# A change to a kernel

A Trainium2 kernel in Tile for eight cores. Each change is traced through the code before it is run; then its result is given, and at the end why.

## The inputs

From the reference program:

~~~python
kernel_name = 'mk_seq_preln_d1_jaxref_r8_70b7c2'
~~~

The reference program's inputs, by name, type and shape, before any split over the cores:

~~~text
L0_attn_x: bfloat16 [2, 1024, 256]
L0_attn_w_in: bfloat16 [1024, 256]
L0_attn_w_out: bfloat16 [256, 512]
L0_attn_conv_w: bfloat16 [512, 1, 4]
L0_attn_conv_b: bfloat16 [512]
L0_attn_D: bfloat16 [512]
L0_ffn_wq: bfloat16 [256, 2048]
L0_ffn_bq: bfloat16 [2048]
L0_ffn_wk: bfloat16 [256, 2048]
L0_ffn_bk: bfloat16 [2048]
L0_ffn_wv: bfloat16 [256, 2048]
L0_ffn_bv: bfloat16 [2048]
L0_ffn_wo: bfloat16 [2048, 256]
L0_ffn_bo: bfloat16 [256]
L0_ffn_ln1_w: bfloat16 [256]
L0_ffn_ln1_b: bfloat16 [256]
L0_ffn_ln2_w: bfloat16 [256]
L0_ffn_ln2_b: bfloat16 [256]
L0_ffn_w_gate: bfloat16 [256, 4]
L0_ffn_we1: bfloat16 [4, 256, 256]
L0_ffn_be1: bfloat16 [4, 256]
L0_ffn_we2: bfloat16 [4, 256, 256]
L0_ffn_be2: bfloat16 [4, 256]
~~~

## The kernel

This version passes the check below. Lines that stand in the diff are not repeated here, as marked.

~~~python
import numpy as np
from concourse import bass, mybir
ALL = ("core_a", "core_b", "hbm")
F32 = mybir.dt.float32
F16 = mybir.dt.float16
BF = mybir.dt.bfloat16
ACT = mybir.ActivationFunctionType
OP = mybir.AluOpType
AX = mybir.AxisListType
GROUPS = [list(range(8))]
SCALE = 128 ** -0.5
# ... lines 12 to 18 stand in the diff
        "L0_ffn_bq": (ALL,),
        "L0_ffn_bk": (ALL,),
        "L0_ffn_bv": (ALL,),
        "L0_ffn_wo": (ALL, None),
    }
def rope_tables():
    inv = 1.0 / 10000.0 ** (np.arange(0, 128, 2, dtype=np.float64) / 128)
    f = inv[:, None] * np.arange(1024)[None, :]
    cos = np.concatenate([np.cos(f), np.cos(f)], 0)
    sin = np.concatenate([-np.sin(f), np.sin(f)], 0)
    return np.stack([cos, sin], 1).astype(np.float16)
def kernel(tc, ins, outs):
    nc = tc.nc
    A = lambda n: ins["L0_attn_" + n][:]
    G = lambda n: ins["L0_ffn_" + n][:]
    out = outs[0][:]
    V, S, P, T, Y = nc.vector, nc.scalar, nc.gpsimd, nc.tensor, nc.sync
    rope_d = nc.inline_tensor(rope_tables(), name="rope_tab")
    with (
        tc.sbuf_pool(name="cst", bufs=1) as cst,
        tc.sbuf_pool(name="wk", bufs=2) as wk,
        tc.psum_pool(name="ps", bufs=2) as ps,
        nc.allow_non_contiguous_dma(reason="small per-channel vectors"),
# ... lines 42 to 87 stand in the diff
        Y.dma_start(out=wg[:], in_=G("w_gate").rearrange("(p k) e -> p k e", k=2))
        onesb = ct([128, 128], BF, "onesb")
        P.memset(onesb[:], 1.0)
        idb = ct([128, 128], BF, "idb")
        P.affine_select(out=idb[:], in_=onesb[:], pattern=[[1, 128]], compare_op=OP.is_equal, fill=0.0,
# ... lines 93 to 403 stand in the diff
~~~

## The check

Each version is built for the chip and then run in the instruction-level simulator with its race detector on. The run must end, and the outputs must be finite and agree with the reference within bounds. A version can fail by a data race, a semaphore race, a deadlock, NaN or inf, wrong values, a read of memory that it has not written, or a refusal by the build. The simulator fills memory that was never written with NaN and refuses most reads of bytes that still belong to an earlier tile. Tile gives a tile its slot at its first write; tiles of one tag take their slots in the order in which the code first writes them, while other ready work may be reordered; a deadlock over slots is found when the kernel is built.

## Change 1, to the kernel above

~~~diff
--- before.py
+++ after.py
@@ -12,7 +12,6 @@
 EPS = 1e-5
 def input_shard_spec():
     return {
-        "L0_attn_x": ("core_a", None, None),
         "L0_ffn_wq": (None, ALL),
         "L0_ffn_wk": (None, ALL),
         "L0_ffn_wv": (None, ALL),
@@ -42,46 +41,55 @@
     ):
         def ct(shape, dt, name):
             return cst.tile(shape, dt, name=name)
+        def wt(shape, dt, name):
+            return wk.tile(shape, dt, name=name)
         pid = Y.partition_id()
-        rq = pid % 4
-        xt = ct([128, 3, 256], BF, "xt")
-        V.memset(xt[:, 2, :], 0.0)
         x = A("x")
-        Y.dma_start(out=xt[:, 0:2, :], in_=x[0, bass.ds(rq * 256, 256), :].rearrange("(t p) c -> p t c", p=128))
-        Y.dma_start(out=xt[0:4, 2, :], in_=x[0, bass.ds(((rq + 3) % 4) * 256 + 252, 4), :], cond=rq > 0,
-                    bounds_check=mybir.BoundsCheck.skip_entire_dma if hasattr(mybir, "BoundsCheck") else None)
+        xt = ct([128, 2, 256], BF, "xt")
+        Y.dma_start(out=xt[:], in_=x[:, bass.ds(pid * 128, 128), :].rearrange("b p c -> p b c"))
+        xh = ct([8, 256], BF, "xh")
+        V.memset(xh[:], 0.0)
+        for b in range(2):
+            Y.dma_start(out=xh[4 * b:4 * b + 4, :], in_=x[b, bass.ds(((pid + 7) % 8) * 128 + 124, 4), :], cond=pid > 0)
+        cb = ct([128, 4, 5], BF, "cb")
         win = ct([128, 2, 4, 256], BF, "win")
-        S.dma_start(out=win[:], in_=A("w_in").rearrange("(two p j) c -> p two j c", two=2, j=4))
+        S.dma_start(out=win[:, 0], in_=A("w_in")[0:512].rearrange("(p j) c -> p j c", j=4))
+        S.dma_start(out=cb[:, :, 0:4], in_=A("conv_w").rearrange("(p j) o t -> p j (o t)", j=4))
+        S.dma_start(out=cb[:, :, 4], in_=A("conv_b").rearrange("(p j) -> p j", j=4))
+        S.dma_start(out=win[:, 1], in_=A("w_in")[512:1024].rearrange("(p j) c -> p j c", j=4))
         wout = ct([128, 2, 512], BF, "wout")
         S.dma_start(out=wout[:], in_=A("w_out").rearrange("(cc p) d -> p cc d", p=128))
-        cw = ct([128, 4, 4], BF, "cw")
-        Y.dma_start(out=cw[:], in_=A("conv_w").rearrange("(p j) o t -> p j (o t)", j=4))
-        vb = ct([128, 24], BF, "vb")
-        Y.dma_start(out=vb[:, 0:4], in_=A("conv_b").rearrange("(p j) -> p j", j=4))
-        Y.dma_start(out=vb[:, 4:8], in_=A("D").rearrange("(p j) -> p j", j=4))
-        for i, n in enumerate(["ln1_w", "ln1_b", "ln2_w", "ln2_b"]):
-            Y.dma_start(out=vb[:, 8 + 2 * i:10 + 2 * i], in_=G(n).rearrange("(p k) -> p k", k=2))
-        Y.dma_start(out=vb[:, 16:18], in_=G("bq").rearrange("(h p) -> p h", p=128))
-        Y.dma_start(out=vb[:, 18:20], in_=G("bk").rearrange("(h p) -> p h", p=128))
-        be1b = ct([128, 4, 2], BF, "be1b")
-        Y.dma_start(out=be1b[:], in_=G("be1").rearrange("e (p k) -> p e k", k=2))
+        vd = ct([128, 4], BF, "vd")
+        Y.dma_start(out=vd[:], in_=A("D").rearrange("(p j) -> p j", j=4))
+        ln1 = ct([128, 2, 2], BF, "ln1")
+        Y.dma_start(out=ln1[:, 0, :], in_=G("ln1_w").rearrange("(p k) -> p k", k=2))
+        Y.dma_start(out=ln1[:, 1, :], in_=G("ln1_b").rearrange("(p k) -> p k", k=2))
         wq = ct([128, 2, 256], BF, "wq")
         wk_ = ct([128, 2, 256], BF, "wk_")
         wv = ct([128, 2, 256], BF, "wv")
         wo = ct([128, 2, 256], BF, "wo")
-        for t, n in ((wq, "wq"), (wk_, "wk"), (wv, "wv")):
-            S.dma_start(out=t[:], in_=G(n).rearrange("(p k) n -> p k n", k=2))
-        rope = ct([128, 2, 1024], F16, "rope")
-        S.dma_start(out=rope[:], in_=rope_d[:])
-        S.dma_start(out=wo[:], in_=G("wo").rearrange("(h p) c -> p h c", p=128))
+        Y.dma_start(out=wq[:], in_=G("wq").rearrange("(p k) n -> p k n", k=2))
+        Y.dma_start(out=wk_[:], in_=G("wk").rearrange("(p k) n -> p k n", k=2))
+        bqk = ct([128, 2, 2], BF, "bqk")
+        Y.dma_start(out=bqk[:, 0, :], in_=G("bq").rearrange("(h p) -> p h", p=128))
+        Y.dma_start(out=bqk[:, 1, :], in_=G("bk").rearrange("(h p) -> p h", p=128))
+        Y.dma_start(out=wv[:], in_=G("wv").rearrange("(p k) n -> p k n", k=2))
         bvb = ct([128, 256], BF, "bvb")
         Y.dma_start(out=bvb[:], in_=G("bv").unsqueeze(0).to_broadcast([128, 256]))
+        rope = ct([128, 2, 1024], F16, "rope")
+        Y.dma_start(out=rope[:], in_=rope_d[:])
         bob = ct([128, 256], BF, "bob")
         Y.dma_start(out=bob[:], in_=G("bo").unsqueeze(0).to_broadcast([128, 256]))
+        Y.dma_start(out=wo[:], in_=G("wo").rearrange("(h p) c -> p h c", p=128))
+        ln2 = ct([128, 2, 2], BF, "ln2")
+        Y.dma_start(out=ln2[:, 0, :], in_=G("ln2_w").rearrange("(p k) -> p k", k=2))
+        Y.dma_start(out=ln2[:, 1, :], in_=G("ln2_b").rearrange("(p k) -> p k", k=2))
         we1 = ct([128, 4, 2, 256], BF, "we1")
         Y.dma_start(out=we1[:], in_=G("we1").rearrange("e (p k) i -> p e k i", k=2))
         we2 = ct([128, 4, 2, 256], BF, "we2")
         Y.dma_start(out=we2[:], in_=G("we2").rearrange("e (p k) d -> p e k d", k=2))
+        be1 = ct([1, 1024], BF, "be1")
+        Y.dma_start(out=be1[:], in_=G("be1").rearrange("e d -> (e d)").unsqueeze(0))
         be2 = ct([1, 1024], BF, "be2")
         Y.dma_start(out=be2[:], in_=G("be2").rearrange("e d -> (e d)").unsqueeze(0))
         wg = ct([128, 2, 4], BF, "wg")
@@ -93,311 +101,399 @@
                         base=0, channel_multiplier=-1)
         idh = ct([128, 128], F16, "idh")
         P.tensor_copy(idh[:], idb[:])
+        nh = ct([128, 2], F32, "nh")
+        P.memset(nh[:], -0.5)
         zf = ct([128, 128], F32, "zf")
         P.memset(zf[:], 0.0)
+        v1 = ct([128, 2, 8, 2, 130], F16, "v1")
+        def rstd(dst, var, n):
+            P.scalar_tensor_tensor(dst, var, EPS, nh[0:dst.shape[0], 0:n], op0=OP.add, op1=OP.pow)
+        def layernorm(dst, src, np_, tag):
+            st = wt([128, 6], F32, "st" + tag)
+            mv = wt([128, 2], F32, "mv" + tag)
+            rs = wt([128, 1], F32, "rs" + tag)
+            V.bn_stats(st[0:np_], src)
+            V.bn_aggr(mv[0:np_], st[0:np_])
+            rstd(rs[0:np_], mv[0:np_, 1:2], 1)
+            V.tensor_scalar(dst, src, mv[0:np_, 0:1], rs[0:np_], op0=OP.subtract, op1=OP.mult)
+        xn = ct([128, 2, 256], F16, "xn")
+        xhn = ct([8, 256], F16, "xhn")
+        layernorm(xn[:, 0, :], xt[:, 0, :], 128, "x")
+        layernorm(xhn[:], xh[:], 8, "h")
+        layernorm(xn[:, 1, :], xt[:, 1, :], 128, "x")
+        winT = ct([128, 2, 8, 128], BF, "winT")
+        for two in range(2):
+            for k in range(2):
+                wp = ps.tile([128, 4, 128], BF, name="wp", tag="s")
+                for j in range(4):
+                    T.transpose(wp[:, j, :], win[:, two, j, k::2], idb[:])
+                S.copy(winT[:, k, two * 4:two * 4 + 4, :], wp[:])
+        dgm = ct([128, 4, 5, 128], BF, "dgm")
+        for j in range(4):
+            (V if j < 2 else P).tensor_tensor(
+                dgm[:, j], idb[:].unsqueeze(1).to_broadcast([128, 5, 128]),
+                cb[:, j, :].unsqueeze(2).to_broadcast([128, 5, 128]), op=OP.mult)
+        vdf = ct([128, 4], F32, "vdf")
+        V.tensor_copy(vdf[:], vd[:])
+        woutT = ct([128, 4, 256], F16, "woutT")
+        wp2 = ps.tile([128, 4, 256], BF, name="wp2", tag="s")
+        for j in range(4):
+            for cc in range(2):
+                T.transpose(wp2[:, j, cc * 128:cc * 128 + 128], wout[:, cc, j::4], idb[:])
+        for j in range(4):
+            S.activation(woutT[:, j, :], wp2[:, j, :], ACT.Copy, scale=vdf[:, j:j + 1])
+        l1f = ct([128, 2, 2], F32, "l1f")
+        V.tensor_copy(l1f[:], ln1[:])
+        xnT = ct([128, 2, 2, 132], F16, "xnT")
+        x1 = ct([128, 2, 256], F32, "x1")
+        xq = ct([128, 2, 256], F32, "xq")
+        every = [ct([128, 8, 256], F16, "every%d" % b) for b in range(2)]
+        def stage_a(b):
+            if b == 0:
+                xnT_ps = ps.tile([128, 2, 136], F16, name="xnT_ps", tag="o")
+                for k in range(2):
+                    T.transpose(xnT_ps[:, k, 0:128], xn[:, b, k::2], idh[:])
+                for k in range(2):
+                    T.transpose(xnT_ps[:, k, 128:136], xhn[:, k::2], idh[0:8, 0:8])
+                V.tensor_copy(xnT[:, 0, :, 4:132], xnT_ps[:, :, 0:128])
+                for bb in range(2):
+                    V.tensor_copy(xnT[:, bb, :, 0:4], xnT_ps[:, :, 128 + 4 * bb:132 + 4 * bb])
+            else:
+                xnT_ps = ps.tile([128, 2, 128], F16, name="xnT_ps1", tag="o")
+                for k in range(2):
+                    T.transpose(xnT_ps[:, k, :], xn[:, b, k::2], idh[:])
+                V.tensor_copy(xnT[:, 1, :, 4:132], xnT_ps[:])
+            xi16 = wt([128, 4, 132], F16, "xi16")
+            for jp in range(2):
+                xi = ps.tile([128, 2, 132], F32, name="xi", tag="p")
+                for u in range(2):
+                    for k in range(2):
+                        T.matmul(xi[:, u, :], lhsT=winT[:, k, 2 * jp + u, :], rhs=xnT[:, b, k, :], start=k == 0, stop=k == 1)
+                V.tensor_copy(xi16[:, 2 * jp:2 * jp + 2, :], xi[:])
+            gt = ps.tile([128, 4, 128], F32, name="gt", tag="s")
+            for j in range(4):
+                for k in range(2):
+                    T.matmul(gt[:, j, :], lhsT=winT[:, k, 4 + j, :], rhs=xnT[:, b, k, 4:132], start=k == 0, stop=k == 1)
+            sg = wt([128, 4, 128], F16, "sg")
+            S.activation(sg[:], gt[:], ACT.Silu)
+            cv = ps.tile([128, 4, 128], F32, name="cv", tag="s")
+            for j in range(4):
+                for t in range(4):
+                    T.matmul(cv[:, j, :], lhsT=dgm[:, j, t, :], rhs=xi16[:, j, 1 + t:129 + t], start=t == 0, stop=False)
+                T.matmul(cv[:, j, :], lhsT=dgm[:, j, 4, :], rhs=onesb[:], start=False, stop=True)
+            sx = wt([128, 4, 128], F16, "sx")
+            hA = wt([128, 4, 128], F16, "hA")
+            y_ps = ps.tile([128, 256], F32, name="y_ps", tag="o")
+            for jp in range(2):
+                js = slice(2 * jp, 2 * jp + 2)
+                S.activation(sx[:, js], cv[:, js], ACT.Silu)
+                V.tensor_tensor(hA[:, js], sx[:, js], sg[:, js], op=OP.mult)
+                for j in (2 * jp, 2 * jp + 1):
+                    T.matmul(y_ps[:], lhsT=hA[:, j, :], rhs=woutT[:, j, :], start=j == 0, stop=j == 3)
+            V.tensor_tensor(x1[:, b, :], y_ps[:], xt[:, b, :], op=OP.add)
+            st1 = wt([128, 6], F32, "st1")
+            mv1 = wt([128, 2], F32, "mv1")
+            V.bn_stats(st1[:], x1[:, b, :])
+            V.bn_aggr(mv1[:], st1[:])
+            ve = wt([128, 1], F32, "ve")
+            V.tensor_scalar(ve[:], mv1[:, 1:2], 1.0 + EPS, EPS * EPS - EPS, op0=OP.mult, op1=OP.add)
+            r12 = wt([128, 1], F32, "r12")
+            rstd(r12[:], ve[:], 1)
+            hn = wt([128, 256], F16, "hn")
+            V.tensor_scalar(hn[:], x1[:, b, :], mv1[:, 0:1], r12[:], op0=OP.subtract, op1=OP.mult)
+            hT = ps.tile([128, 2, 128], F16, name="hT", tag="o")
+            mine = ct([128, 2, 128], F16, "mine%d" % b)
+            for k in range(2):
+                T.transpose(hT[:, k, :], hn[:, k::2], idh[:])
+            for k in range(2):
+                V.tensor_scalar(mine[:, k, :], hT[:, k, :], l1f[:, 0, k:k + 1], l1f[:, 1, k:k + 1], op0=OP.mult, op1=OP.add)
+            with tc.collective(replica_groups=GROUPS, shared_outs=[every[b][:]], sems=1, stream="g%d" % b) as cc:
+                (recv,) = cc.sems
+                cc.remote_dma_broadcast_einops(every[b][:], mine[:].rearrange("p k t -> p (k t)"), remote_sem=recv, repeat="R p f -> S p R f")
+                cc.wait_inc(recv, 16, acquire=[every[b][:]])
+            return mv1
+        def residual(b, mv1):
+            rs = wt([128, 1], F32, "rs1")
+            rstd(rs[:], mv1[:, 1:2], 1)
+            V.tensor_scalar(xq[:, b, :], x1[:, b, :], mv1[:, 0:1], rs[:], op0=OP.subtract, op1=OP.mult)
+            P.tensor_tensor(xq[:, b, :], xq[:, b, :], bob[:], op=OP.add)
+            P.tensor_tensor(x1[:, b, :], x1[:, b, :], xq[:, b, :], op=OP.add)
+        mvs = [stage_a(b) for b in range(2)]
         maskq = ct([128, 128], F32, "maskq")
         P.affine_select(out=maskq[:], in_=zf[:], pattern=[[-1, 128]], compare_op=OP.is_ge, fill=-1e30,
                         base=0, channel_multiplier=1)
         maskk = ct([128, 128], BF, "maskk")
         P.affine_select(out=maskk[:], in_=zf[:], pattern=[[1, 128]], compare_op=OP.is_ge, fill=-1e30,
                         base=0, channel_multiplier=-1)
-        vf = ct([128, 24], F32, "vf")
-        cwf = ct([128, 4, 4], F32, "cwf")
-        be1f = ct([128, 4, 2], F32, "be1f")
-        V.tensor_copy(cwf[:], cw[:])
-        V.tensor_copy(vf[:, 0:20], vb[:, 0:20])
-        P.tensor_copy(be1f[:], be1b[:])
-        def rstd(dst, src, n):
-            lv = wk.tile([128, n], F32, name="lv%d" % n)
-            S.activation(lv[:], src, ACT.Ln)
-            S.activation(dst, lv[:], ACT.Exp, scale=-0.5)
-        st = ct([128, 3, 6], F32, "st")
-        mv = ct([128, 3, 2], F32, "mv")
-        for g in range(3):
-            V.bn_stats(st[:, g, :], xt[:, g, :])
-            V.bn_aggr(mv[:, g, :], st[:, g, :])
-        ve = ct([128, 3], F32, "ve")
-        V.tensor_scalar(ve[:], mv[:, :, 1], EPS, None, op0=OP.add)
-        rs = ct([128, 3], F32, "rs")
-        rstd(rs[:], ve[:], 3)
-        xn = ct([128, 3, 256], F16, "xn")
-        for g in range(3):
-            V.tensor_scalar(xn[:, g, :], xt[:, g, :], mv[:, g, 0:1], rs[:, g:g + 1], op0=OP.subtract, op1=OP.mult)
-        xnT_ps = ps.tile([128, 2, 260], F16, name="xnT_ps", tag="o")
-        for k in range(2):
-            T.transpose(xnT_ps[:, k, 0:4], xn[0:4, 2, k::2], idh[0:4, 0:4])
-            for t in range(2):
-                T.transpose(xnT_ps[:, k, 4 + t * 128:132 + t * 128], xn[:, t, k::2], idh[:])
-        xnT = ct([128, 2, 260], F16, "xnT")
-        V.tensor_copy(xnT[:], xnT_ps[:])
-        winT = ct([128, 2, 8, 128], BF, "winT")
-        for two in range(2):
-            for k in range(2):
-                wp = ps.tile([128, 4, 128], BF, name="wp", tag="s")
-                for j in range(4):
-                    T.transpose(wp[:, j, :], win[:, two, j, k::2], idb[:])
-                S.copy(winT[:, k, two * 4:two * 4 + 4, :], wp[:])
-        woutT = ct([128, 4, 256], F16, "woutT")
-        wp2 = ps.tile([128, 4, 256], BF, name="wp2", tag="s")
-        for j in range(4):
-            for cc in range(2):
-                T.transpose(wp2[:, j, cc * 128:cc * 128 + 128], wout[:, cc, j::4], idb[:])
-        for j in range(4):
-            V.tensor_scalar(woutT[:, j, :], wp2[:, j, :], vf[:, 4 + j:5 + j], None, op0=OP.mult)
-        sg = ct([128, 4, 256], F16, "sg")
-        sx = ct([128, 4, 256], F16, "sx")
-        hA = ct([128, 4, 256], F16, "hA")
-        for j in range(4):
-            xi = ps.tile([128, 260], F32, name="xi", tag="p")
-            for k in range(2):
-                T.matmul(xi[:], lhsT=winT[:, k, j, :], rhs=xnT[:, k, :], start=k == 0, stop=k == 1)
-            gt = ps.tile([128, 256], F32, name="gt", tag="s")
-            for k in range(2):
-                T.matmul(gt[:], lhsT=winT[:, k, 4 + j, :], rhs=xnT[:, k, 4:260], start=k == 0, stop=k == 1)
-            acc = wk.tile([128, 256], F32, name="acc")
-            S.activation(acc[:], xi[:, 4:260], ACT.Identity, bias=vf[:, j:j + 1], scale=cwf[:, j, 3:4])
-            for t in range(3):
-                V.scalar_tensor_tensor(acc[:], xi[:, 1 + t:257 + t], cwf[:, j, t:t + 1], acc[:], op0=OP.mult, op1=OP.add)
-            S.activation(sg[:, j, :], gt[:], ACT.Silu)
-            S.activation(sx[:, j, :], acc[:], ACT.Silu)
-            V.tensor_tensor(hA[:, j, :], sx[:, j, :], sg[:, j, :], op=OP.mult)
-        y_ps = ps.tile([128, 2, 256], F32, name="y_ps", tag="o")
-        for t in range(2):
-            for j in range(4):
-                T.matmul(y_ps[:, t, :], lhsT=hA[:, j, t * 128:t * 128 + 128], rhs=woutT[:, j, :], start=j == 0, stop=j == 3)
-        x1 = ct([128, 2, 256], F32, "x1")
-        st1 = ct([128, 2, 6], F32, "st1")
-        mv1 = ct([128, 2, 2], F32, "mv1")
-        ve1 = ct([128, 2, 2], F32, "ve1")
-        rs1 = ct([128, 2, 2], F32, "rs1")
-        hn = ct([128, 2, 256], F16, "hn")
-        for t in range(2):
-            V.tensor_tensor(x1[:, t, :], y_ps[:, t, :], xt[:, t, :], op=OP.add)
-            V.bn_stats(st1[:, t, :], x1[:, t, :])
-            V.bn_aggr(mv1[:, t, :], st1[:, t, :])
-        V.tensor_scalar(ve1[:, 0, :], mv1[:, :, 1], 1.0 + EPS, EPS * EPS, op0=OP.mult, op1=OP.add)
-        V.tensor_scalar(ve1[:, 1, :], mv1[:, :, 1], EPS, None, op0=OP.add)
-        rstd(rs1[:].rearrange("p a b -> p (a b)"), ve1[:].rearrange("p a b -> p (a b)"), 4)
-        for t in range(2):
-            V.tensor_scalar(hn[:, t, :], x1[:, t, :], mv1[:, t, 0:1], rs1[:, 0, t:t + 1], op0=OP.subtract, op1=OP.mult)
-        hT_ps = ps.tile([128, 2, 256], F16, name="hT_ps", tag="o")
-        mine = ct([128, 2, 256], F16, "mine")
-        for k in range(2):
-            for t in range(2):
-                T.transpose(hT_ps[:, k, t * 128:t * 128 + 128], hn[:, t, k::2], idh[:])
-            V.tensor_scalar(mine[:, k, :], hT_ps[:, k, :], vf[:, 8 + k:9 + k], vf[:, 10 + k:11 + k], op0=OP.mult, op1=OP.add)
-        every = ct([128, 8, 512], F16, "every")
-        with tc.collective(replica_groups=GROUPS, shared_outs=[every[:]], sems=1) as cc:
-            (recv,) = cc.sems
-            cc.remote_dma_broadcast_einops(every[:], mine[:].rearrange("p k t -> p (k t)"), remote_sem=recv, repeat="R p f -> S p R f")
-            cc.wait_inc(recv, 16, acquire=[every[:]])
-        xq = ct([128, 2, 256], F32, "xq")
-        for t in range(2):
-            V.tensor_scalar(xq[:, t, :], x1[:, t, :], mv1[:, t, 0:1], rs1[:, 1, t:t + 1], op0=OP.subtract, op1=OP.mult)
-            P.tensor_tensor(xq[:, t, :], xq[:, t, :], bob[:], op=OP.add)
-            P.tensor_tensor(x1[:, t, :], x1[:, t, :], xq[:, t, :], op=OP.add)
-        send = ct([128, 8, 512], F16, "send")
+        P.memset(v1[:, :, :, :, 128:130], 1.0)
+        bqf = ct([128, 2, 2], F32, "bqf")
+        P.tensor_copy(bqf[:], bqk[:])
+        l2f = ct([128, 2, 2], F32, "l2f")
+        P.tensor_copy(l2f[:], ln2[:])
+        send = [ct([128, 8, 258], F16, "send%d" % b) for b in range(2)]
+        for b in range(2):
+            P.memset(send[b][:, :, 256:258], 0.0)
         rl = ct([128, 4, 8], F32, "rl")
-        v1 = ct([128, 2, 8, 2, 130], F16, "v1")
-        P.memset(v1[:, :, :, :, 128:130], 1.0)
         qk = [ct([128, 2, 1024], F16, "qk%d" % i) for i in range(4)]
         on = [ct([128, 8, 2, 128], F16, "on%d" % b) for b in range(2)]
-        def project(b, h):
+        def project(b, h, cq):
             i = 2 * b + h
-            q0 = wk.tile([128, 2, 1024], F16, name="q0")
-            qs = wk.tile([128, 2, 1024], F16, name="qs")
+            q0 = wt([128, 2, 512], F16, "q0")
+            qs = wt([128, 2, 512], F16, "qs")
             for w in range(2):
-                wt = (wq, wk_)[w]
-                for cq in range(2):
-                    pp = ps.tile([128, 512], F32, name="pp", tag="p")
-                    for k in range(2):
-                        T.matmul(pp[:], lhsT=wt[:, k, h * 128:h * 128 + 128],
-                                 rhs=every[:, 4 * b + 2 * cq:4 * b + 2 * cq + 2, k * 256:k * 256 + 256],
-                                 start=k == 0, stop=k == 1)
-                    S.activation(q0[:, w, cq * 512:cq * 512 + 512], pp[:], ACT.Identity,
-                                 bias=vf[:, 16 + 2 * w + h:17 + 2 * w + h])
+                w_t = (wq, wk_)[w]
+                pp = ps.tile([128, 512], F32, name="pp", tag="p")
+                for k in range(2):
+                    T.matmul(pp[:], lhsT=w_t[:, k, h * 128:h * 128 + 128],
+                             rhs=every[b][:, 4 * cq:4 * cq + 4, k * 128:k * 128 + 128], start=k == 0, stop=k == 1)
+                S.activation(q0[:, w, :], pp[:], ACT.Identity, bias=bqf[:, w, h:h + 1])
             Y.dma_start(out=qs[0:64], in_=q0[64:128])
             Y.dma_start(out=qs[64:128], in_=q0[0:64])
-            cosb = rope[:, 0:1, :].to_broadcast([128, 2, 1024])
-            sinb = rope[:, 1:2, :].to_broadcast([128, 2, 1024])
+            sl = slice(cq * 512, cq * 512 + 512)
+            cosb = rope[:, 0:1, sl].to_broadcast([128, 2, 512])
+            sinb = rope[:, 1:2, sl].to_broadcast([128, 2, 512])
             V.tensor_tensor(q0[:], q0[:], cosb, op=OP.mult)
             V.tensor_tensor(qs[:], qs[:], sinb, op=OP.mult)
-            V.tensor_tensor(qk[i][:], q0[:], qs[:], op=OP.add)
-        def values(b):
-            for tp in range(4):
-                pv = ps.tile([128, 2, 256], F32, name="pv", tag="p")
-                for u in range(2):
-                    for k in range(2):
-                        T.matmul(pv[:, u, :], lhsT=every[:, 4 * b + tp, k * 256 + u * 128:k * 256 + u * 128 + 128],
-                                 rhs=wv[:, k, :], start=k == 0, stop=k == 1)
-                for u in range(2):
-                    V.tensor_tensor(v1[:, b, 2 * tp + u, :, 0:128], pv[:, u, :].rearrange("p (h d) -> p h d", h=2),
-                                    bvb[:].rearrange("p (h d) -> p h d", h=2), op=OP.add)
+            V.tensor_tensor(qk[i][:, :, sl], q0[:], qs[:], op=OP.add)
+        def values(b, tp):
+            pv = ps.tile([128, 2, 256], F32, name="pv", tag="p")
+            for u in range(2):
+                for k in range(2):
+                    T.matmul(pv[:, u, :], lhsT=every[b][:, 2 * tp + u, k * 128:k * 128 + 128],
+                             rhs=wv[:, k, :], start=k == 0, stop=k == 1)
+            V.tensor_tensor(v1[:, b, 2 * tp:2 * tp + 2, :, 0:128], pv[:].rearrange("p u (h d) -> p u h d", h=2),
+                            bvb[:].rearrange("p (h d) -> p h d", h=2).unsqueeze(1).to_broadcast([128, 2, 2, 128]), op=OP.add)
         def shift_block(i):
             q, k = qk[i][:, 0, 0:128], qk[i][:, 1, 0:128]
             s0 = ps.tile([128, 128], F32, name="s0", tag="o")
             T.matmul(s0[:], lhsT=q, rhs=k, start=True, stop=True)
-            sm = wk.tile([128, 128], F32, name="sm")
+            sm = wt([128, 128], F32, "sm")
             V.tensor_tensor(sm[:], s0[:], maskq[:], op=OP.add)
-            m = wk.tile([128, 1], F32, name="m")
+            m = wt([128, 1], F32, "m")
             V.tensor_reduce(m[:], sm[:], axis=AX.X, op=OP.max)
-            mb = wk.tile([128, 1], BF, name="mb")
+            mb = wt([128, 1], BF, "mb")
             V.tensor_copy(mb[:], m[:])
             cs = ps.tile([128, 1], F32, name="cs", tag="o")
             T.matmul(cs[:], lhsT=onesb[:], rhs=mb[:], start=True, stop=True)
-            c = wk.tile([128, 1], F32, name="c")
-            V.tensor_scalar(c[:], cs[:], 1.5 / 128, None, op0=OP.mult)
-            negc = wk.tile([128, 1], F32, name="negc")
+            c = wt([128, 1], F32, "c")
+            V.tensor_scalar(c[:], cs[:], 1.6 / 128, None, op0=OP.mult)
+            negc = wt([128, 1], F32, "negc")
             V.tensor_scalar(negc[:], c[:], -SCALE, None, op0=OP.mult)
-            cm = wk.tile([128, 1], F32, name="cm")
+            cm = wt([128, 1], F32, "cm")
             V.tensor_tensor(cm[:], c[:], m[:], op=OP.subtract)
-            dg = wk.tile([128, 128], BF, name="dg")
+            dg = wt([128, 128], BF, "dg")
             V.tensor_scalar(dg[:], idb[:], cm[:], None, op0=OP.mult)
             return negc, dg
+        PACKS = [
+            [[(0, 0, 0), (1, 512, 128), (3, 896, 384)], [(2, 0, 256)]],
+            [[(0, 0, 0), (1, 512, 0)], [(2, 0, 0), (3, 512, 0)], [(4, 0, 0), (5, 512, 128), (7, 896, 384)], [(6, 0, 256)]],
+        ]
+        def scores(i, c, negc, dg):
+            pt = wt([128, 1280 + 2048 * c], BF, "pt%d" % c)
+            base, where = 0, {}
+            for pk in PACKS[c]:
+                sp = ps.tile([128, 1024], F32, name="sp", tag="s")
+                size = 0
+                for kb, off, q0 in pk:
+                    w = 512 - q0
+                    size += w
+                    T.matmul(sp[:, off:off + w], lhsT=qk[i][:, 1, kb * 128:kb * 128 + 128],
+                             rhs=qk[i][:, 0, c * 512 + q0:c * 512 + 512], start=True, stop=kb < 4 * c)
+                    if c == 0 and kb == 0:
+                        T.matmul(sp[:, 0:128], lhsT=onesb[:], rhs=dg[:], start=False, stop=False)
+                    if kb >= 4 * c:
+                        T.matmul(sp[:, off:off + 128], lhsT=idb[:], rhs=maskk[:], start=False, stop=True)
+                    where[kb] = base + off - q0
+                S.activation(pt[:, base:base + size], sp[:, 0:size], ACT.Exp, bias=negc[:], scale=SCALE)
+                base += size
+            return pt, where
+        def normalise(b, h, qb, ov):
+            i = 2 * b + h
+            V.reciprocal(rl[:, i, qb:qb + 2], ov[:, :, 128])
+            V.tensor_tensor(on[b][:, qb:qb + 2, h, :], ov[:, :, 0:128],
+                            rl[:, i, qb:qb + 2].unsqueeze(2).to_broadcast([128, 2, 128]), op=OP.mult)
+        def pv_pair(b, h, c, qp, pt, where):
+            ov = ps.tile([128, 2, 130], F32, name="ov", tag="o")
+            for u in range(2):
+                qb = 4 * c + 2 * qp + u
+                for kb in range(qb + 1):
+                    o = where[kb] + (qb - 4 * c) * 128
+                    T.matmul(ov[:, u, 0:129], lhsT=pt[:, o:o + 128], rhs=v1[:, b, kb, h, 0:129],
+                             start=kb == 0, stop=kb == qb)
+            normalise(b, h, 4 * c + 2 * qp, ov)
+        def output(b, qp):
+            op_ = ps.tile([128, 2, 2, 128], F16, name="op_", tag="o")
+            for u in range(2):
+                for h in range(2):
+                    T.transpose(op_[:, u, h, :], on[b][:, 2 * qp + u, h, :], idh[:])
+            oT = wt([128, 2, 2, 128], F16, "oT")
+            S.copy(oT[:], op_[:])
+            yp = ps.tile([128, 2, 256], F32, name="yp", tag="p")
+            for u in range(2):
+                for h in range(2):
+                    T.matmul(yp[:, u, :], lhsT=oT[:, u, h, :], rhs=wo[:, h, :], start=h == 0, stop=h == 1)
+            V.tensor_copy(send[b][:, 2 * qp:2 * qp + 2, 0:256], yp[:])
+        recvt = [ct([128, 8, 258], F16, "recvt%d" % b) for b in range(2)]
+        def exchange(b, tag):
+            with tc.collective(replica_groups=GROUPS, shared_outs=[recvt[b][:]], sems=1, stream=tag) as cc:
+                (recv,) = cc.sems
+                cc.remote_dma_broadcast_einops(recvt[b][:], send[b][:], remote_sem=recv, rearrange="R p S f -> S p R f")
+                cc.wait_inc(recv, 16, acquire=[recvt[b][:]])
+        eo = [ct([128, 8, 256], BF, "eo%d" % b) for b in range(2)]
+        def moe(b, tag):
+            rv = recvt[b]
+            r4 = wt([128, 4, 256], F16, "r4")
+            V.tensor_tensor(r4[:], rv[:, 0:4, 0:256], rv[:, 4:8, 0:256], op=OP.add)
+            V.tensor_tensor(r4[:, 0:2, :], r4[:, 0:2, :], r4[:, 2:4, :], op=OP.add)
+            V.tensor_tensor(r4[:, 0, :], r4[:, 0, :], r4[:, 1, :], op=OP.add)
+            h2 = wt([128, 256], F32, "h2")
+            V.tensor_tensor(h2[:], r4[:, 0, :], xq[:, b, :], op=OP.add)
+            acc = wt([128, 256], F32, "acc")
+            P.tensor_tensor(acc[:], x1[:, b, :], r4[:, 0, :], op=OP.add)
+            n2 = wt([128, 256], F16, "n2")
+            layernorm(n2[:], h2[:], 128, "2")
+            nT = ps.tile([128, 2, 128], F16, name="nT", tag="o")
+            n2T = wt([128, 2, 128], F16, "n2T")
+            for k in range(2):
+                T.transpose(nT[:, k, :], n2[:, k::2], idh[:])
+            for k in range(2):
+                V.tensor_scalar(n2T[:, k, :], nT[:, k, :], l2f[:, 0, k:k + 1], l2f[:, 1, k:k + 1], op0=OP.mult, op1=OP.add)
+            lg = ps.tile([128, 4], F32, name="lg", tag="o")
+            for k in range(2):
+                T.matmul(lg[:], lhsT=n2T[:, k, :], rhs=wg[:, k, :], start=k == 0, stop=k == 1)
+            s1 = lambda n: wt([128, 1], F32, n)
+            gm = s1("gm")
+            V.tensor_reduce(gm[:], lg[:], axis=AX.X, op=OP.max)
+            gd = wt([128, 4], F32, "gd")
+            V.tensor_scalar(gd[:], lg[:], gm[:], None, op0=OP.subtract)
+            ge = wt([128, 4], F32, "ge")
+            gs = s1("gs")
+            S.activation(ge[:], gd[:], ACT.Exp, accum_out=gs[:])
+            hp = ps.tile([128, 8, 128], F32, name="hp", tag="s")
+            for e in range(4):
+                for ic in range(2):
+                    T.matmul(hp[:, 2 * e + ic, :], lhsT=be1[0:1, e * 256 + ic:e * 256 + 256:2], rhs=onesb[0:1, :], start=True, stop=False)
+            hm = wt([128, 8, 128], F16, "hm")
+            for eh in range(2):
+                for e in (2 * eh, 2 * eh + 1):
+                    for ic in range(2):
+                        for k in range(2):
+                            T.matmul(hp[:, 2 * e + ic, :], lhsT=we1[:, e, k, ic::2], rhs=n2T[:, k, :], start=False, stop=k == 1)
+                S.activation(hm[:, 4 * eh:4 * eh + 4, :], hp[:, 4 * eh:4 * eh + 4, :], ACT.Gelu)
+            gr = s1("gr")
+            V.reciprocal(gr[:], gs[:])
+            pr = wt([128, 8], F32, "pr")
+            P.memset(pr[:], -1.0)
+            V.tensor_scalar(pr[:, 0:4], ge[:], gr[:], None, op0=OP.mult)
+            top = wt([128, 8], F32, "top")
+            V.max(top[:], pr[:])
+            mid = s1("mid")
+            V.tensor_tensor(mid[:], top[:, 0:1], top[:, 1:2], op=OP.add)
+            V.tensor_scalar(mid[:], mid[:], -0.5, None, op0=OP.mult)
+            th = wt([128, 4], F32, "th")
+            S.activation(th[:], pr[:, 0:4], ACT.Tanh, bias=mid[:])
+            sel = wt([128, 4], F32, "sel")
+            V.tensor_scalar(sel[:], pr[:, 0:4], top[:, 1:2], 0.5, op0=OP.is_ge, op1=OP.mult)
+            comb = wt([128, 4], F32, "comb")
+            V.scalar_tensor_tensor(comb[:], th[:], 1.0, sel[:], op0=OP.add, op1=OP.mult)
+            mp = ps.tile([128, 4, 256], F32, name="mp", tag="s")
+            for e in range(4):
+                T.matmul(mp[:, e, :], lhsT=onesb[0:1, :], rhs=be2[0:1, e * 256:e * 256 + 256], start=True, stop=False)
+            outb = wt([128, 256], BF, "outb")
+            for e in range(4):
+                for ic in range(2):
+                    T.matmul(mp[:, e, :], lhsT=hm[:, 2 * e + ic, :], rhs=we2[:, e, ic, :], start=False, stop=ic == 1)
+                dst = acc if e < 3 else outb
+                V.scalar_tensor_tensor(dst[:], mp[:, e, :], comb[:, e:e + 1], acc[:], op0=OP.mult, op1=OP.add)
+            with tc.collective(replica_groups=GROUPS, shared_outs=[eo[b][:]], sems=1, stream=tag) as cc:
+                (recv,) = cc.sems
+                cc.remote_dma_broadcast_einops(eo[b][:], outb[:], remote_sem=recv, repeat="R p f -> S p R f")
+                cc.wait_inc(recv, 16, acquire=[eo[b][:]])
+            Y.dma_start(out=out[b].rearrange("(r p) c -> p r c", p=128), in_=eo[b][:])
         def attend(b, h):
             i = 2 * b + h
             negc, dg = shift_block(i)
-            for c in range(2):
-                packs = []
-                if c == 0:
-                    packs = [[(0, 0, 0), (1, 512, 128), (3, 896, 384)], [(2, 0, 256)]]
-                else:
-                    packs = [[(0, 0, 0), (1, 512, 0)], [(2, 0, 0), (3, 512, 0)],
-                             [(4, 0, 0), (5, 512, 128), (7, 896, 384)], [(6, 0, 256)]]
-                pt = wk.tile([128, 1280 + 2048 * c], BF, name="pt%d" % c)
-                base, where = 0, {}
-                for pk in packs:
-                    sp = ps.tile([128, 1024], F32, name="sp", tag="s")
-                    size = 0
-                    for kb, off, q0 in pk:
-                        w = 512 - q0
-                        size += w
-                        first = c == 0 and kb == 0
-                        T.matmul(sp[:, off:off + w], lhsT=qk[i][:, 1, kb * 128:kb * 128 + 128],
-                                 rhs=qk[i][:, 0, c * 512 + q0:c * 512 + 512], start=True, stop=kb < 4 * c)
-                        if first:
-                            T.matmul(sp[:, 0:128], lhsT=onesb[:], rhs=dg[:], start=False, stop=False)
-                        if kb >= 4 * c:
-                            T.matmul(sp[:, off:off + 128], lhsT=idb[:], rhs=maskk[:], start=False, stop=True)
-                        where[kb] = base + off - q0
-                    S.activation(pt[:, base:base + size], sp[:, 0:size], ACT.Exp, bias=negc[:], scale=SCALE)
-                    base += size
+            p0, w0 = scores(i, 0, negc, dg)
+            p1, w1 = scores(i, 1, negc, dg)
+            for c, (p, w) in enumerate(((p0, w0), (p1, w1))):
                 for qp in range(2):
-                    ov = ps.tile([128, 2, 130], F32, name="ov", tag="o")
-                    for u in range(2):
-                        qb = 4 * c + 2 * qp + u
-                        for kb in range(qb + 1):
-                            o = where[kb] + (qb - 4 * c) * 128
-                            T.matmul(ov[:, u, 0:129], lhsT=pt[:, o:o + 128], rhs=v1[:, b, kb, h, 0:129],
-                                     start=kb == 0, stop=kb == qb)
-                    qb = 4 * c + 2 * qp
-                    V.reciprocal(rl[:, i, qb:qb + 2], ov[:, :, 128])
-                    V.tensor_tensor(on[b][:, qb:qb + 2, h, :], ov[:, :, 0:128],
-                                    rl[:, i, qb:qb + 2].unsqueeze(2).to_broadcast([128, 2, 128]), op=OP.mult)
-        def output(b):
-            for qp in range(4):
-                op_ = ps.tile([128, 2, 2, 128], F16, name="op_", tag="o")
-                for u in range(2):
-                    for h in range(2):
-                        T.transpose(op_[:, u, h, :], on[b][:, 2 * qp + u, h, :], idh[:])
-                oT = wk.tile([128, 2, 2, 128], F16, name="oT")
-                S.copy(oT[:], op_[:])
-                yp = ps.tile([128, 2, 256], F32, name="yp", tag="p")
-                for u in range(2):
-                    for h in range(2):
-                        T.matmul(yp[:, u, :], lhsT=oT[:, u, h, :], rhs=wo[:, h, :], start=h == 0, stop=h == 1)
-                V.tensor_copy(send[:, 4 * b + qp, :], yp[:].rearrange("p u c -> p (u c)"))
+                    pv_pair(b, h, c, qp, p, w)
+                    if h == 1:
+                        output(b, 2 * c + qp)
+        def prepare(b, h):
+            project(b, h, 0)
+            if h == 0:
+                values(b, 0)
+                values(b, 1)
+            project(b, h, 1)
+            if h == 0:
+                values(b, 2)
+                values(b, 3)
+        def check():
+            lo = wt([128, 32], F32, "lo")
+            okv = wt([128, 32], F32, "okv")
+            rlf = rl[:].rearrange("p a b -> p (a b)")
+            V.tensor_scalar(lo[:], rlf, 2.0 ** -116, None, op0=OP.is_ge)
+            V.scalar_tensor_tensor(okv[:], rlf, 2.0 ** 101, lo[:], op0=OP.is_le, op1=OP.mult)
+            okn = wt([128, 1], F32, "okn")
+            V.tensor_reduce(okn[:], okv[:], axis=AX.X, op=OP.add)
+            V.tensor_scalar(send[1][:, :, 256], okn[:].to_broadcast([128, 8]), 32.0, -1.0, op0=OP.subtract, op1=OP.mult)
+        prepare(0, 0)
         for b in range(2):
-            project(b, 0)
-            values(b)
-            project(b, 1)
-            attend(b, 0)
-            attend(b, 1)
-            output(b)
-        recvt = ct([128, 8, 512], F16, "recvt")
-        with tc.collective(replica_groups=GROUPS, shared_outs=[recvt[:]], sems=1) as cc:
-            (recv,) = cc.sems
-            cc.remote_dma_broadcast_einops(recvt[:], send[:], remote_sem=recv, rearrange="R p S f -> S p R f")
-            cc.wait_inc(recv, 16, acquire=[recvt[:]])
-        r4 = ct([128, 4, 512], F16, "r4")
-        V.tensor_tensor(r4[:], recvt[:, 0:4, :], recvt[:, 4:8, :], op=OP.add)
-        V.tensor_tensor(r4[:, 0:2, :], r4[:, 0:2, :], r4[:, 2:4, :], op=OP.add)
-        V.tensor_tensor(r4[:, 0, :], r4[:, 0, :], r4[:, 1, :], op=OP.add)
-        h2 = ct([128, 2, 256], F32, "h2")
-        st2 = ct([128, 2, 6], F32, "st2")
-        mv2 = ct([128, 2, 2], F32, "mv2")
-        for t in range(2):
-            V.tensor_tensor(h2[:, t, :], r4[:, 0, t * 256:t * 256 + 256], xq[:, t, :], op=OP.add)
-            V.bn_stats(st2[:, t, :], h2[:, t, :])
-            V.bn_aggr(mv2[:, t, :], st2[:, t, :])
-        ve2 = ct([128, 2], F32, "ve2")
-        V.tensor_scalar(ve2[:], mv2[:, :, 1], EPS, None, op0=OP.add)
-        rs2 = ct([128, 2], F32, "rs2")
-        rstd(rs2[:], ve2[:], 2)
-        n2 = ct([128, 2, 256], F16, "n2")
-        for t in range(2):
-            V.tensor_scalar(n2[:, t, :], h2[:, t, :], mv2[:, t, 0:1], rs2[:, t:t + 1], op0=OP.subtract, op1=OP.mult)
-        nT_ps = ps.tile([128, 2, 256], F16, name="nT_ps", tag="o")
-        n2T = ct([128, 2, 256], F16, "n2T")
-        for k in range(2):
-            for t in range(2):
-                T.transpose(nT_ps[:, k, t * 128:t * 128 + 128], n2[:, t, k::2], idh[:])
-            V.tensor_scalar(n2T[:, k, :], nT_ps[:, k, :], vf[:, 12 + k:13 + k], vf[:, 14 + k:15 + k], op0=OP.mult, op1=OP.add)
-        acc2 = ct([128, 2, 256], F32, "acc2")
-        for t in range(2):
-            P.tensor_tensor(acc2[:, t, :], x1[:, t, :], r4[:, 0, t * 256:t * 256 + 256], op=OP.add)
-        lg = ps.tile([128, 2, 4], F32, name="lg", tag="o")
-        for t in range(2):
-            for k in range(2):
-                T.matmul(lg[:, t, :], lhsT=n2T[:, k, t * 128:t * 128 + 128], rhs=wg[:, k, :], start=k == 0, stop=k == 1)
-        sm4 = lambda n: ct([128, 2, 4], F32, n)
-        bc = lambda ap: ap.unsqueeze(2).to_broadcast([128, 2, 4])
-        gm = ct([128, 2], F32, "gm")
-        V.tensor_reduce(gm[:], lg[:], axis=AX.X, op=OP.max)
-        gd = sm4("gd")
-        V.tensor_tensor(gd[:], lg[:], bc(gm[:]), op=OP.subtract)
-        ge = sm4("ge")
-        S.activation(ge[:], gd[:], ACT.Exp)
-        gs = ct([128, 2], F32, "gs")
-        V.tensor_reduce(gs[:], ge[:], axis=AX.X, op=OP.add)
-        gr = ct([128, 2], F32, "gr")
-        V.reciprocal(gr[:], gs[:])
-        pr = ct([128, 2, 8], F32, "pr")
-        P.memset(pr[:], -1.0)
-        V.tensor_tensor(pr[:, :, 0:4], ge[:], bc(gr[:]), op=OP.mult)
-        top = ct([128, 2, 8], F32, "top")
-        for t in range(2):
-            V.max(top[:, t, :], pr[:, t, :])
-        pd = sm4("pd")
-        V.tensor_tensor(pd[:], pr[:, :, 0:4], bc(top[:, :, 0]), op=OP.subtract)
-        pe = sm4("pe")
-        S.activation(pe[:], pd[:], ACT.Exp)
-        sel = sm4("sel")
-        V.tensor_tensor(sel[:], pr[:, :, 0:4], bc(top[:, :, 1]), op=OP.is_ge)
-        V.tensor_tensor(pe[:], pe[:], sel[:], op=OP.mult)
-        V.tensor_reduce(gs[:], pe[:], axis=AX.X, op=OP.add)
-        V.reciprocal(gr[:], gs[:])
-        comb = sm4("comb")
-        V.tensor_tensor(comb[:], pe[:], bc(gr[:]), op=OP.mult)
-        hm = ct([128, 4, 2, 256], F16, "hm")
-        for e in range(4):
-            hp = ps.tile([128, 2, 256], F32, name="hp", tag="s")
-            for ic in range(2):
-                for k in range(2):
-                    T.matmul(hp[:, ic, :], lhsT=we1[:, e, k, ic::2], rhs=n2T[:, k, :], start=k == 0, stop=k == 1)
-                S.activation(hm[:, e, ic, :], hp[:, ic, :], ACT.Gelu, bias=be1f[:, e, ic:ic + 1])
-        outb = ct([128, 2, 256], BF, "outb")
-        for e in range(4):
-            mp = ps.tile([128, 2, 256], F32, name="mp", tag="p")
-            for t in range(2):
-                T.matmul(mp[:, t, :], lhsT=onesb[0:1, :], rhs=be2[0:1, e * 256:e * 256 + 256], start=True, stop=False)
-                for ic in range(2):
-                    T.matmul(mp[:, t, :], lhsT=hm[:, e, ic, t * 128:t * 128 + 128], rhs=we2[:, e, ic, :], start=False, stop=ic == 1)
-                dst = acc2 if e < 3 else outb
-                V.scalar_tensor_tensor(dst[:, t, :], mp[:, t, :], comb[:, t, e:e + 1], acc2[:, t, :], op0=OP.mult, op1=OP.add)
-        eo = ct([128, 8, 512], BF, "eo")
-        with tc.collective(replica_groups=GROUPS, shared_outs=[eo[:]], sems=1) as cc:
-            (recv,) = cc.sems
-            cc.remote_dma_broadcast_einops(eo[:], outb[:].rearrange("p t c -> p (t c)"), remote_sem=recv, repeat="R p f -> S p R f")
-            cc.wait_inc(recv, 16, acquire=[eo[:]])
-        Y.dma_start(out=out.rearrange("b (r t p) c -> p (b r) t c", t=2, p=128), in_=eo[:].rearrange("p r (t c) -> p r t c", t=2))
+            residual(b, mvs[b])
+        prepare(0, 1)
+        attend(0, 0)
+        prepare(1, 0)
+        attend(0, 1)
+        exchange(0, "e0")
+        prepare(1, 1)
+        attend(1, 0)
+        moe(0, "f0")
+        attend(1, 1)
+        check()
+        exchange(1, "e1")
+        moe(1, "f1")
+        bad = wt([128, 1], F32, "bad")
+        V.tensor_reduce(bad[:], recvt[1][:, :, 256], axis=AX.X, op=OP.add)
+        badb = wt([128, 1], BF, "badb")
+        V.tensor_copy(badb[:], bad[:])
+        bt = ps.tile([128, 1], F32, name="bt", tag="o")
+        T.matmul(bt[:], lhsT=onesb[:], rhs=badb[:], start=True, stop=True)
+        bi = ct([128, 1], mybir.dt.int32, "bi")
+        V.tensor_copy(bi[:], bt[:])
+        flag = nc.values_load(bi[0:1, 0:1], min_val=0, max_val=1 << 20)
+        with tc.If(flag > 0):
+            for b in range(2):
+                for h in range(2):
+                    i = 2 * b + h
+                    for qp in range(4):
+                        ov = ps.tile([128, 2, 130], F32, name="ov", tag="o")
+                        for u in range(2):
+                            qb = 2 * qp + u
+                            n = (qb + 1) * 128
+                            sp = ps.tile([128, 1024], F32, name="sp", tag="s")
+                            for lo in range(0, n, 512):
+                                hi = min(n, lo + 512)
+                                T.matmul(sp[:, lo:hi], lhsT=qk[i][:, 0, qb * 128:qb * 128 + 128], rhs=qk[i][:, 1, lo:hi],
+                                         start=True, stop=hi < n)
+                            T.matmul(sp[:, n - 128:n], lhsT=maskk[:], rhs=idb[:], start=False, stop=True)
+                            m = wt([128, 1], F32, "m")
+                            V.tensor_reduce(m[:], sp[:, 0:n], axis=AX.X, op=OP.max)
+                            negm = wt([128, 1], F32, "negm")
+                            V.tensor_scalar(negm[:], m[:], -SCALE, None, op0=OP.mult)
+                            pf = wt([128, 1024], BF, "pf")
+                            S.activation(pf[:, 0:n], sp[:, 0:n], ACT.Exp, bias=negm[:], scale=SCALE)
+                            pT_ps = ps.tile([128, 8, 128], BF, name="pT_ps", tag="p")
+                            for kb in range(qb + 1):
+                                T.transpose(pT_ps[:, kb, :], pf[:, kb * 128:kb * 128 + 128], idb[:])
+                            pT = wt([128, 8, 128], BF, "pT")
+                            V.tensor_copy(pT[:, 0:qb + 1, :], pT_ps[:, 0:qb + 1, :])
+                            for kb in range(qb + 1):
+                                T.matmul(ov[:, u, 0:129], lhsT=pT[:, kb, :], rhs=v1[:, b, kb, h, 0:129], start=kb == 0, stop=kb == qb)
+                        normalise(b, h, 2 * qp, ov)
+                        if h == 1:
+                            output(b, qp)
+            for b in range(2):
+                exchange(b, "e%d" % b)
+            for b in range(2):
+                moe(b, "f%d" % b)
~~~

### Trace

1. The hunks, in order.
 - Input spec: the `L0_attn_x` entry goes.
 - Loads: `xt` becomes [128,2,256], with a new `xh` [8,256] halo, `cb` (taps plus bias), split `win` loads, and `ln1`, `bqk`, `ln2`, `vd`. `be1` becomes a [1,1024] row.
 - Front: `rstd` moves to GpSimd with `pow`. The convolution becomes diagonal matmuls (`dgm`). `stage_a(b)` carries two gathers on streams `g0`, `g1`.
 - Attention: the same packs, split into functions; half-width `project`; the constant 1.5 becomes 1.6.
 - Exchange and `moe` per batch: `recvt`, `eo`, `hp` and `mp` (both two-bank, tag `s`), with bias rows issued first.
 - Tail: `check`, `flag`, and a recomputation under `tc.If`.

2. Sharding. Does `x[b, pid*128 ...]` match the rest? `pid` 0..7 covers rows 0..1023 in both batches. The visible spec names no other attention input, and `w_in` is read whole, so an unnamed input is taken as whole; the elided lines hold no visible contradiction. `every[b][:, R]` is token block R, and the store `"(r p) c -> p r c"` uses the same r.

3. Halo. `V.memset(xh[:], 0.0)` fills all 8 partitions, then DMAs replace rows 0..3 and 4..7 when `pid > 0`. At pid 0, (0-0)*rstd is 0, so the convolution sees zeros. At pid 3 the start is 2*128+124 = 380, the four rows before 384. `xhn[:, k::2]` transposes to [128,8]; column 4*bb+i goes to `xnT[:, bb, :, 0:4]`. Both batches' halos are written at b=0, before b=1 reads. The F16 transposes have even, unit-step runs.

4. Convolution. The output at t=3 reads `xi16[:, j, 4:132]`, the current token; t=0 reads `1:129`, three earlier. The lhsT is a diagonal, so each channel keeps its own taps. The bias diagonal times `onesb` adds conv_b. Each `cv[:, j]` group has five matmuls, finished before the next j's `start=t == 0`, so clearing the bank's bits harms no open group. `y_ps` holds a single group, j=0..3, in its own bank; its start clears nothing open.

5. Statistics. `rstd(r12, ve, 1)` adds EPS to (1+EPS)*var + EPS²-EPS, giving the old `ve1[:,0]`. All operands of `P.scalar_tensor_tensor` lie in SBUF. `nh` is -0.5, written by the memset. The Trainium skill does not say whether `pow` is available on GpSimd; nothing printed shows a refusal.

6. PSUM space. Tag `s` has at most 4 KiB per slot (`sp`, `hp`, `mp`): 2 slots, 4 banks. Tags `o` and `p` each fit one bank per slot: 2 and 2 banks. The total is 8, which fits. SBUF constants come to about 115 KiB and two copies of the work tags to about 65 KiB, below 208.

7. Slots. `mv1` is first written twice and held until `residual`; `bufs=2` covers both. `hp` holds one `s` slot until its Gelus; `mp` is first written after it, and later `sp` tiles follow `mp`. Those releases depend on earlier writes only, so no slot cycle appears. `pt0` and `pt1` are released after their pair matmuls.

8. Scores. In pack `(1,512,128),(3,896,384)` both pieces share bank 1. kb=1 gets its score matmul and mask before kb=3's `start=True`. Closed by that order in the loop. In the `tc.If` path, n=1024 adds the mask in bank 1 right after that bank's score matmul, so it accumulates.

9. Does the router still match? For the best expert, tanh(p1-(p1+p2)/2) = tanh((p1-p2)/2), and (1+that)*0.5 is the two-way softmax. `sel` carries the 0.5 and zero for the others. `pr` columns 4..7 are -1 from the memset. Equal.

10. `hp` accumulation. Is the preloaded bias still added? The first loop issues, for all e and ic, `T.matmul(hp[:, 2 * e + ic, :], lhsT=be1[...], ..., start=True, stop=False)`. Each slice is 128 fp32 = 512 bytes, so slices 0..3 share bank 0 and 4..7 bank 1. The Trainium skill's PSUM page states that a matmul with `first_mm` clears the written bits of the whole 2 KiB bank in the written quadrants, keeping the data.
 - Slice 0 start: its bits set. Slice 1 start: slice 0's bits cleared. Slice 2 clears slice 1's; slice 3 clears slice 2's.
 - When the weights arrive, `T.matmul(hp[:, 0, :], we1 k=0, start=False)` finds clear bits and overwrites. k=1 then adds. The slice holds W·n without be1.
 - Slices 1 and 2 behave the same. Slice 3 keeps its bits and gets W·n plus bias. Bank 1: slices 4, 5, 6 lose theirs, 7 keeps it.

 Six of eight slices lose be1. The old code had the bias in the Gelu's `bias=be1f[...]`, so this is new.

11. `mp` accumulation. `mp[:, e, :]` is 1 KiB, so e=0,1 share a bank and e=2,3 the next. The four `start=True` bias matmuls precede all `start=False` ones. e=1's start clears e=0's bits; `hm` with ic=0 then overwrites be2 of expert 0. Expert 2 loses its own to e=3. The old `mp` ran bias and both ic per slice before the next start, so there it survived. Could queue order save it? The bias matmuls are written first and need only constants; the `we2` matmuls wait for `hm`. No printed edge makes each bias start directly before its own group.

12. Exchange and flag. `send[b][:, :, 256:258]` is memset, columns 0:256 are filled by `output`, and `check` writes column 256 of `send[1]` before `exchange(1, "e1")`. Every core sums the same eight values, so `flag` is the same on all cores and the collectives under `tc.If` are entered by all or none. `rl` is fully written: four i, eight qb each, before `check`.

13. Weighing. No race, slot cycle or unwritten read was found. The certain finding is steps 10 and 11: on a chip be1 is dropped on three quarters of the hidden units and be2 on experts 0 and 2, with finite results and no hardware error. Its size depends on the drawn be1 and be2, which the page does not print. Both accesses are deterministic, so the forecast is wrong values, with a real chance of passing.

Verdict before the run: it gives wrong values (chance of passing: 40 in 100).

### Result

The version was refused by the build.

~~~text
ValueError: I-172: Engine Pool is invalid for TensorScalarPtr instruction. Must be DVE. A scalar_tensor_tensor runs only on the Vector engine (DVE), and the compiler refuses the program. Use nc.vector.scalar_tensor_tensor
~~~

## Trying a fix

The message refuses a TensorScalarPtr instruction on Pool and says that a scalar_tensor_tensor runs only on the Vector engine. The only printed call of that kind on `P` is in `rstd`: `P.scalar_tensor_tensor(dst, var, EPS, nh[...], op0=OP.add, op1=OP.pow)`, which change 1 added. The first `layernorm` call already reaches it, and `stage_a`, `residual` and `moe` reach it too. The other printed calls of this instruction are on `V`. A repair has to supply (var + EPS) ** -0.5 from an allowed engine, without returning to the Ln and Exp pair. Both operands after `var` are constants, so a two-immediate `V.tensor_scalar` supplies it in one instruction; the tensor `nh` of -0.5 then has no reader and goes. The one helper cures all callers.

~~~diff
--- before.py
+++ after.py
@@ -102,11 +102,9 @@
         idh = ct([128, 128], F16, "idh")
         P.tensor_copy(idh[:], idb[:])
-        nh = ct([128, 2], F32, "nh")
-        P.memset(nh[:], -0.5)
         zf = ct([128, 128], F32, "zf")
         P.memset(zf[:], 0.0)
         v1 = ct([128, 2, 8, 2, 130], F16, "v1")
         def rstd(dst, var, n):
-            P.scalar_tensor_tensor(dst, var, EPS, nh[0:dst.shape[0], 0:n], op0=OP.add, op1=OP.pow)
+            V.tensor_scalar(dst, var, EPS, -0.5, op0=OP.add, op1=OP.pow)
         def layernorm(dst, src, np_, tag):
             st = wt([128, 6], F32, "st" + tag)
~~~

No scalar_tensor_tensor is left on Pool, and the new call computes the same value with the form already used for `ve`. Removing `nh` only lowers the SBUF total. The open risks are `pow` on this engine and the fault of steps 10 and 11 that the refusal hid: bias rows in `hp` and `mp` lose their written bits to later starts in the same bank. The odds are near even. Chance of passing: 52 in 100.

The patched version stopped with an error in the simulator.

~~~text
concourse.bass_interp.WorkerFailure: Worker process crashed during simulation: 1 (exit code 1), 2 (exit code 1), 3 (exit code 1), 4 (exit code 1), 5 (exit code 1), 7 (exit code 1), 8 (exit code 1)
Worker 1 raised NotImplementedError: DVE TensorScalarPtr wait:S[DVE_88]>=4 out=[dt.float32@rsx_167_set:[[1, 128], [1, 1]]] in=[dt.float32@mvx_166_set+1:[[2, 128], [1, 1]], 0.00001, -0.5] op0=AluOpType.add reverse0=False op1=AluOpType.pow reverse1=False apply_transpose=False is_tensor_scalar_addr=False is_scalar_tensor_tensor=False is_tensor_tensor_scan=False negate_second_output=False  update:S[DVE_88]++1 layer=timed_kernel: pow has no VectorE implementation on trn2 (neuron-cc rejects it); use GpSimd
(The other workers' errors are in this exception's `raised`, and on stderr.)
~~~

### A second try, on top of the first

The first try's patch fell short: the refusal of scalar_tensor_tensor on Pool is gone, but `pow` went to an engine without it. Worker 1 stops in the `rstd` of `layernorm` (tiles `rsx` and `mvx`) at a DVE TensorScalarPtr with 0.00001 and -0.5, whose op1 is pow; the message says that pow has no VectorE implementation on trn2 and names GpSimd. The two messages together allow an add on `V` and a pow on `P` in another form. `P.tensor_tensor`, which the kernel already uses, avoids TensorScalarPtr on Pool altogether; its exponent comes from `nh`, restored here. Steps 10 and 11 named a second fault, which neither message reaches: starts in a shared bank drop bias rows of `hp` and `mp`. Each bias matmul now directly precedes its own group.

~~~diff
--- before.py
+++ after.py
@@ -102,9 +102,12 @@
         idh = ct([128, 128], F16, "idh")
         P.tensor_copy(idh[:], idb[:])
+        nh = ct([128, 2], F32, "nh")
+        P.memset(nh[:], -0.5)
         zf = ct([128, 128], F32, "zf")
         P.memset(zf[:], 0.0)
         v1 = ct([128, 2, 8, 2, 130], F16, "v1")
         def rstd(dst, var, n):
-            V.tensor_scalar(dst, var, EPS, -0.5, op0=OP.add, op1=OP.pow)
+            V.tensor_scalar(dst, var, EPS, None, op0=OP.add)
+            P.tensor_tensor(dst, dst, nh[0:dst.shape[0], 0:n], op=OP.pow)
         def layernorm(dst, src, np_, tag):
             st = wt([128, 6], F32, "st" + tag)
@@ -369,11 +372,9 @@
             S.activation(ge[:], gd[:], ACT.Exp, accum_out=gs[:])
             hp = ps.tile([128, 8, 128], F32, name="hp", tag="s")
-            for e in range(4):
-                for ic in range(2):
-                    T.matmul(hp[:, 2 * e + ic, :], lhsT=be1[0:1, e * 256 + ic:e * 256 + 256:2], rhs=onesb[0:1, :], start=True, stop=False)
             hm = wt([128, 8, 128], F16, "hm")
             for eh in range(2):
                 for e in (2 * eh, 2 * eh + 1):
                     for ic in range(2):
+                        T.matmul(hp[:, 2 * e + ic, :], lhsT=be1[0:1, e * 256 + ic:e * 256 + 256:2], rhs=onesb[0:1, :], start=True, stop=False)
                         for k in range(2):
                             T.matmul(hp[:, 2 * e + ic, :], lhsT=we1[:, e, k, ic::2], rhs=n2T[:, k, :], start=False, stop=k == 1)
@@ -396,8 +397,7 @@
             V.scalar_tensor_tensor(comb[:], th[:], 1.0, sel[:], op0=OP.add, op1=OP.mult)
             mp = ps.tile([128, 4, 256], F32, name="mp", tag="s")
+            outb = wt([128, 256], BF, "outb")
             for e in range(4):
                 T.matmul(mp[:, e, :], lhsT=onesb[0:1, :], rhs=be2[0:1, e * 256:e * 256 + 256], start=True, stop=False)
-            outb = wt([128, 256], BF, "outb")
-            for e in range(4):
                 for ic in range(2):
                     T.matmul(mp[:, e, :], lhsT=hm[:, 2 * e + ic, :], rhs=we2[:, e, ic, :], start=False, stop=ic == 1)
~~~

The only `pow` is now a tensor_tensor on Pool with both operands in SBUF, and the Vector engine does only the add. The value is the same, and `nh` is written once before any reader. The moved bias matmuls leave every `hp` and `mp` group closed before the next start in its bank. Open risks are a refusal of pow in this form, and a race or a wrong value in the gathers or under `tc.If`, which no run has reached yet. Chance of passing: 66 in 100.

The patched version passed the check.

The run confirms that the build takes `pow` as a Pool `tensor_tensor` and that the outputs agree; the patched version was not run on a chip. The patch cures the refusal. It gives up the one-instruction `rstd` on Pool and the bias rows of `hp` and `mp` issued ahead. No run tested the bias hunks alone, so whether the check needs them is unproven.

## Why change 1 failed

Two rules decide the case, and both come from the messages: `scalar_tensor_tensor` is refused on GpSimd, which stopped change 1, and `pow` is not available on the Vector engine on trn2, which stopped the first try. In the patch the add and the power go to different engines, the power as a `tensor_tensor`. The earlier kernel came up against neither rule: it took the root with `S.activation` Ln and Exp, and both of its printed `scalar_tensor_tensor` calls were on `V`.

On a chip. The build refuses this version, so no program exists and nothing reaches a chip.

The trace in hindsight. Step 5 went wrong. It had the line `P.scalar_tensor_tensor` in hand, checked that its operands lie in SBUF, and asked only whether `pow` exists on GpSimd. The answer to that was yes, but it never asked whether the instruction itself may be issued there. The printed code gave a hint: every other `scalar_tensor_tensor`, removed or added, is written on `V`, while `P` carries `tensor_tensor`, `tensor_copy`, `memset` and `affine_select`. Its close, "nothing printed shows a refusal", rested on the absence of a rule. Step 13 carried the gap into its forecast: it weighed wrong values against a pass and left out a refusal by the build.

Steps 10 and 11 named a second fault, which no run reached. By the Trainium skill's PSUM page on `first_mm` clearing a whole 2 KiB bank, it stands: six of eight `hp` slices and experts 0 and 2 in `mp` lose their bias. The patched version does not have it, since each group's start, bias and weights now come together before the next start in the bank. Whether those losses would have exceeded the bounds was not run.

To carry over. When a change moves an instruction to another engine, check first that this instruction kind is allowed on that engine, and separately that the engine has its ALU op; here `scalar_tensor_tensor` on GpSimd and `pow` on the Vector engine were both refused, while `tensor_tensor` with `pow` on GpSimd was accepted.
